# A change to a kernel

A Trainium2 kernel in raw Bass. Each change is traced through the code before it is run; then its result is given, and at the end why.

## The inputs

From the reference program:

~~~python
kernel_name = 'mk_recurrent_d1_jaxref_r4_a6d66e'
_drawn_inputs = setup_inputs
def setup_inputs(seed: int=0):
    np.random.seed(seed)
    _w = jnp.asarray
    def _L0_attn_setup():
        import jax, jax.numpy as jnp
        import numpy as np
        THETA = 10000.0
        def _rope_tables(seq_len, dk, dtype):
            pos = jnp.arange(seq_len, dtype=jnp.float32)[:, None]
            k = jnp.arange(dk // 2, dtype=jnp.float32)[None, :]
            angle = pos / THETA ** (2.0 * k / dk)
            return (jnp.sin(angle).astype(dtype), jnp.cos(angle).astype(dtype))
        def _apply_rope(t, sin, cos):
            even = t[..., 0::2]
            odd = t[..., 1::2]
            even_out = even * cos - odd * sin
            odd_out = even * sin + odd * cos
            out = jnp.stack([even_out, odd_out], axis=-1)
            return out.reshape(t.shape)
        key = jax.random.key(seed)
        ks = jax.random.split(key, 5)
        b, s, d = (2, 512, 256)
        std = np.sqrt(2.0 / (d + d))
        return {'x': jax.random.normal(ks[0], (b, s, d), dtype=jnp.float32), 'wq': jax.random.normal(ks[1], (d, d), dtype=jnp.float32) * std, 'wk': jax.random.normal(ks[2], (d, d), dtype=jnp.float32) * std, 'wv': jax.random.normal(ks[3], (d, d), dtype=jnp.float32) * std, 'wo': jax.random.normal(ks[4], (d, d), dtype=jnp.float32) * std}
    _L0_attn_in = _L0_attn_setup()
    def _L0_ffn_setup():
        import jax, jax.numpy as jnp
        import numpy as np
        DIM = 256
        HIDDEN = 768
        SCALE = 1.0 / 127.0
        def _dequant(w_int, dtype):
            return w_int.astype(dtype) * jnp.asarray(SCALE, dtype)
        key = jax.random.key(seed)
        k_x, k_g, k_u, k_d = jax.random.split(key, 4)
        x = jax.random.normal(k_x, (4, 512, DIM), dtype=jnp.float32)
        w_gate = jax.random.randint(k_g, (HIDDEN, DIM), -127, 128, dtype=jnp.int32)
        w_up = jax.random.randint(k_u, (HIDDEN, DIM), -127, 128, dtype=jnp.int32)
        w_down = jax.random.randint(k_d, (DIM, HIDDEN), -127, 128, dtype=jnp.int32)
        return {'x': x, 'w_gate': w_gate, 'w_up': w_up, 'w_down': w_down}
    _L0_ffn_in = _L0_ffn_setup()
    _d = {'L0_attn_x': _L0_attn_in['x'], 'L0_attn_wq': _L0_attn_in['wq'], 'L0_attn_wk': _L0_attn_in['wk'], 'L0_attn_wv': _L0_attn_in['wv'], 'L0_attn_wo': _L0_attn_in['wo'], 'L0_ffn_w_gate': _L0_ffn_in['w_gate'], 'L0_ffn_w_up': _L0_ffn_in['w_up'], 'L0_ffn_w_down': _L0_ffn_in['w_down']}
    _x0 = _d['L0_attn_x']
    _d['L0_attn_x'] = jax.random.normal(jax.random.fold_in(jax.random.key(seed), 1), (8, 1024, 256), dtype=_x0.dtype)
    del _x0
    return _d
def setup_inputs(seed=0):
    import zlib
    import numpy as np
    out = dict(_drawn_inputs(seed))
    spreads = {}
    factors = {}
    for name, (base, spread) in spreads.items():
        noise = np.random.default_rng([zlib.crc32(name.encode()), seed]).standard_normal(out[name].shape)
        drawn = base * np.exp(spread * noise) if base else spread * noise
        out[name] = jnp.asarray(drawn.astype(out[name].dtype))
    for name, factor in factors.items():
        out[name] = (out[name] * factor).astype(out[name].dtype)
    return out
~~~

## The kernel

This version passes the check below. Parts that the changes do not touch are left out, as marked.

~~~python
import concourse.bass as bass
from concourse import mybir
from contextlib import ExitStack
F32 = mybir.dt.float32
F16 = mybir.dt.float16
BF16 = mybir.dt.bfloat16
I32 = mybir.dt.int32
ACT = mybir.ActivationFunctionType
ALU = mybir.AluOpType
AX = mybir.AxisListType
P = 128
B, S, D = 8, 1024, 256
H, DK = 16, 16
# ... lines 14 to 17 left out
KD = D // P
MH = HID // P
CH = 512
CT = CH // P
HALVES = S // CH
PAIRS = DK // 2
GH = 4
NG = H // GH
QB = S // P
# ... lines 27 to 33 left out
SLOTS = 3
# ... lines 35 to 42 left out
        self.sem = ctx.enter_context(nc.semaphore(name))
# ... lines 44 to 47 left out
    def after(self, step, count=None):
# ... lines 49 to 51 left out
def wait(eng, stage, step, count=None):
    eng.wait_ge(stage.sem, stage.after(step, count))
def hold(eng, sem):
    eng.sem_inc(sem, 1)
def earlier(step, n):
    return step[0], step[1] - n
class Chain:
    def __init__(self, eng, sem):
        self.eng, self.sem, self.n = eng, sem, 0
# ... lines 61 to 64 left out
def project_phase(nc, ps, keep, x, wq, wk, wv, wo, w_gate, w_up, w_down, cs, scratch):
    q_parts_d, k_parts_d, v_d, gate_d = scratch
    ident, identh, woT, gs, g_st = keep["ident"], keep["identh"], keep["woT"], keep["gs"], keep["g_st"]
    pick, future, exp_table, s_c = keep["pick"], keep["future"], keep["exp_table"], keep["s_c"]
    ctx = ExitStack()
    with ctx:
        sb = lambda n, s, d: ctx.enter_context(nc.sbuf_tensor(n, s, d))
        sem = lambda n: ctx.enter_context(nc.semaphore(n))
# ... lines 73 to 106 left out
        t_pe, t_hi, t_lo = stage("t_pe", 1), stage("t_hi", 1), stage("t_lo", 1)
# ... lines 108 to 140 left out
        def normalise(dve, step):
            c = step[1] % HALVES
            wait(dve, x_hi, earlier(step, 1))
            wait(dve, x_lo, earlier(step, 1))
            wait(dve, ln_rs, step)
            for a in range(CT):
                ins = dve.tensor_scalar(xn[:, a], xs[:, c, a], mv[:, a, 0:1], rstd[:, a:a + 1],
                                        ALU.subtract, ALU.mult)
            ins.then_inc(ln_xn.sem, 1)
# ... lines 150 to 256 left out
                ch(dve.tensor_tensor(keep["oscale"][:, :], winv[:, 2:3], winv[:, 3:4], ALU.mult))
# ... lines 258 to 320 left out
        with nc.Block() as block:
# ... lines 322 to 358 left out
            def low_part(eng, step, i):
                wait(eng, rot_add, step, i + 1)
                wait(eng, part_hi, step, i + 1)
                eng.tensor_tensor(parts[i][step[1]][:, 1], rr[i][:, :, :], parts[i][step[1]][:, 0],
                                  ALU.subtract).then_inc(part_lo[i].sem, 1)
            def low(eng, step, m):
                if m in (0, LOW_POOL):
                    wait(eng, down_pe, earlier(step, 1))
                wait(eng, hid_hi, step, m + 1)
                eng.tensor_tensor(hl[:, m], h32[:, m % NH], hh[:, m], ALU.subtract).then_inc((lo_pool if m < LOW_POOL else lo_dve).sem, 1)
# ... lines 369 to 371 left out
            def _(dve):
                for s in (t_lo, rot_mul, hid, part_lo[0], lo_dve):
                    s.start(dve)
                def take_low(step):
                    wait(dve, t_pe, step)
                    dve.tensor_copy(xTl.rearrange("p k s -> p (k s)")[:, :], ps[:, T0 + 1, :].bitcast(F16)).then_inc(t_lo.sem, 1)
                dve.wait_ge(s_const, 16)
                def rotate(step, i, pe_stage):
                    c = step[1]
                    wait(dve, rot_add, earlier(step, 1), i + 1)
# ... lines 382 to 386 left out
                def hidden(step, m):
# ... lines 388 to 391 left out
                    dve.scalar_tensor_tensor(out=h32[:, m % NH], in0=ps[:, FFN[m] + 1, :], scalar=QSCALE * HSCALE,
                                             in1=sg[:, m % NH], op0=ALU.mult, op1=ALU.mult).then_inc(hid.sem, 1)
# ... lines 394 to 413 left out
            def _(pool):
# ... lines 415 to 432 left out
                def rotated(step, i):
                    wait(pool, part_hi, earlier(step, 1), i + 1)
                    wait(pool, part_lo[i], earlier(step, 1))
                    wait(pool, rot_mul, step, i + 1)
                    pool.tensor_tensor(rr[i][:, :, :], tq[i][:, :, 0, :], tq[i][:, :, 1, :], ALU.add).then_inc(rot_add.sem, 1)
# ... lines 438 to 450 left out
            def _(act):
                for s in (t_hi, part_hi, v_act, silu, hid_hi, gate_act):
                    s.start(act)
                def take_high(step):
                    wait(act, t_pe, step)
                    act.activation(xTh.rearrange("p k s -> p (k s)")[:, :], ps[:, T0, :].bitcast(F16), ACT.Copy).then_inc(t_hi.sem, 1)
                def high_part(step, i):
                    wait(act, qk_st, earlier(step, 2))
                    wait(act, rot_add, step, i + 1)
                    act.activation(parts[i][step[1]][:, 0], rr[i][:, :, :], ACT.Copy).then_inc(part_hi.sem, 1)
                def values(step):
                    wait(act, v_st, earlier(step, 1))
                    wait(act, v_pe, step)
                    act.activation(vs[:, :, :, 0:DK].rearrange("p a h v -> p (a h) v"),
                                   ps[:, V0:V0 + 2, :].rearrange("p c (h v) -> p (c h) v", v=DK),
                                   ACT.Copy).then_inc(v_act.sem, 1)
                def gate(step, m):
# ... lines 468 to 470 left out
                    act.activation(sg[:, m % NH], ps[:, FFN[m], :], ACT.Silu, scale=QSCALE).then_inc(silu.sem, 1)
                def high(step, m):
                    if m == 0:
                        wait(act, down_pe, earlier(step, 1))
                    wait(act, hid, step, m + 1)
                    act.activation(hh[:, m], h32[:, m % NH], ACT.Copy).then_inc(hid_hi.sem, 1)
                take_high((0, 0))
                def chunk(step, more):
# ... lines 479 to 498 left out
                    wait(act, g_st, earlier(step, 2))
                    for j in range(2):
                        wait(act, down_pe, step, j + 1)
                        act.activation(gs[:, step[1], 2 * j:2 * j + 2].rearrange("p a d -> p (a d)"), ps[:, V0 + j, :],
                                       ACT.Silu, scale=QSCALE / HSCALE).then_inc(gate_act.sem, 1)
                over_batches(act, chunk)
            @block.tensor
            def _(pe):
                for s in (q_pe, k_pe, v_pe, gu_pe, down_pe):
                    s.start(pe)
                def transposes(step):
                    wait(pe, t_lo, earlier(step, 1))
                    wait(pe, t_hi, earlier(step, 1))
# ... lines 512 to 520 left out
                def chunk(step, more):
                    wait(pe, t_hi, step)
                    wait(pe, t_lo, step)
                    products = ((xTh, 0), (xTl, 0), (xTh, 1))
                    terms = [(kd, xx, wp) for kd in range(KD) for xx, wp in products]
                    for i, done in enumerate((q_pe, k_pe)):
                        wait(pe, hid, earlier(step, 1), (MH, MH - 1)[i])
# ... lines 528 to 532 left out
                    wait(pe, gate_act, earlier(step, 1))
# ... lines 534 to 577 left out
def key_units():
    units = []
    for c in range(S // CH):
        for kb in range((c + 1) * CT):
            lo = max(kb * P, c * CH)
# ... lines 583 to 592 left out
    for qb, lo, slot in ((1, 0, 0), (5, CH, 1), (6, CH, 1), (2, 0, 0)):
        units.append((slot, [(j, qb, lo, 2 * P) for j in range(PAIR)]))
    for (q0, lo0), (q1, lo1), slot in (((0, 0), (4, CH), 1), ((2, 2 * P), (6, 6 * P), 2)):
        units.append((slot, [(j, q, lo, P) for j in range(PAIR) for q, lo in ((q0, lo0), (q1, lo1))]))
# ... lines 597 to 607 left out
def attention_phase(nc, ps, keep, x, scratch, out):
    q_parts_d, k_parts_d, v_d, gate_d = scratch
    ident, identh, woT, escale, oscale = (keep[n] for n in ("ident", "identh", "woT", "escale", "oscale"))
    pick, future, exp_table, s_c = keep["pick"], keep["future"], keep["exp_table"], keep["s_c"]
    MAXU, EXPU = query_units(), key_units()
# ... lines 613 to 618 stand in the diff
    ctx = ExitStack()
    with ctx:
        sb = lambda n, s, d: ctx.enter_context(nc.sbuf_tensor(n, s, d))
        sem = lambda n: ctx.enter_context(nc.semaphore(n))
        stage = lambda n, k: Stage(ctx, nc, n, k, NG)
        for g in range(1, NG):
# ... lines 625 to 629 left out
        mxp = [sb(f"mxp{i}", [P, GH, QB, SLOTS_Q], F32) for i in range(2)]
        mxa = [sb(f"mxa{i}", [P, GH * QB], F32) for i in range(2)]
        mneg = sb("mneg", [GH * QB, P], F32)
        mp = sb("mp", [GH * QB, MAXROWS, P], F16)
# ... lines 634 to 648 stand in the diff
        mx_join, mx_t, mx_neg, mx_parts = stage("mx_join", 1), stage("mx_t", 1), stage("mx_neg", 1), stage("mx_parts", MAXROWS)
        mx_ld = stage("mx_ld", 16 * 2 * MAXROWS)
        st_pe, expo, causal = stage("st_pe", NU), stage("expo", NU), stage("causal", ND)
        pv_pe, o_act, o_pe = stage("pv_pe", NSTEP), stage("o_act", 2), stage("o_pe", 2)
        o_rec, o_norm = stage("o_rec", 2), stage("o_norm", 2)
        o_ld = [sem(f"o_ld{c}") for c in range(HALVES)]
        t_hi, t_lo, t_tr, t_ev, t_wo, t_out, t_mul, t_add = (Stage(ctx, nc, n, 1, QB) for n in (
            "ta_hi", "ta_lo", "t_tr", "t_ev", "t_wo", "t_out", "t_mul", "t_add"))
        o_st = [Stage(ctx, nc, f"o_st{c}", 16, 1) for c in range(HALVES)]
# ... lines 658 to 661 left out
        x_v, gate_v, out_v = halves(x), halves(gate_d), halves(out)
        def nth(step, n):
            b, g = step
            d = (g + n) // NG
            return (b + d if d else b), (g + n) % NG
        def ahead(step, n):
            b, g = step
            return not isinstance(b, int) or b * NG + g + n < B * NG
# ... lines 670 to 677 left out
        def slot_of(turn):
            return 2 * (turn % SLOTS)
        ORDER = "EMEMEMEMEMEMEMEMEMEMEEMEEMEEMEMEMEMEM-M"
        E_TURN, M_TURN = ([t for t, kind in enumerate(ORDER) if kind == k] for k in "EM")
        TURNS = len(ORDER)
        assert TURNS % SLOTS == 0 and len(E_TURN) == NU and len(M_TURN) == NM
        def wait_slot(pe, step, turn):
            while True:
                turn -= SLOTS
                if turn < 0 and step == (0, 0):
                    ms, u = first_maxima[turn]
                    wait(pe, max_dve, ms, u + 1)
                    return
                if turn < 0:
                    step, turn = nth(step, -1), turn + TURNS
                if ORDER[turn] == "E":
                    wait(pe, expo, step, E_TURN.index(turn) + 1)
                    return
                todo = maxima_of(step)
                if ORDER[turn] == "M" and M_TURN.index(turn) < len(todo):
                    ms, u = todo[M_TURN.index(turn)]
# ... lines 699 to 714 stand in the diff
                return (CT if c else 0) + kb if c else kb
            last_of = {}
            for u in range(NU):
                last_of[key_step(u)] = u
            V_AT = (9, 13, 15, 15, 20, 23, 26, 34, 37, TURNS + 1, TURNS + 3, TURNS + 7)
            late = [s for s in range(NSTEP) if V_AT[s] >= TURNS]
            TAKE1, OUT1, NORM1 = 3, 17, 9
            TAKE0, OUT0, NORM0 = 8, 23, 10
# ... lines 723 to 728 stand in the diff
            def _(sp):
                mx_ld.start(sp)
                for s in o_st:
# ... lines 732 to 736 left out
                def load_max(step):
                    g = step[1]
                    wait(sp, st_pe, earlier(step, NG))
# ... lines 740 to 751 left out
                def load_output(b, c):
                    if isinstance(b, int) and b == 0 and c == 0:
                        wait(sp, g_st, (B - 1, HALVES - 1))
                    wait(sp, t_add, (b - 1, (c + 1) * CT - 1))
                    sp.dma_start(gt[:, c], gate_v[b, c]).then_inc(o_ld[c], 16)
                    sp.dma_start(xt[:, c], x_v[b, c]).then_inc(o_ld[c], 16)
                def store_output(b, c):
                    wait(sp, t_add, (b, (c + 1) * CT - 1))
                    sp.dma_start(out_v[b, c], zt[:, c]).then_inc(o_st[c].sem, 16)
                def group(step, prev):
                    b, g = step
                    if ahead(step, 3):
                        wait(sp, st_pe, earlier(step, 1))
                        load_stacks(sp, keep, parts_d, nth(step, 3))
                    if prev:
                        if ahead(step, 1):
                            wait(sp, pv_pe, nth(step, -1))
                            load_v(nth(step, 1))
                    before = output_tiles((b, 1))[0]
                    if g == 1 and before:
                        load_output(b - 1, 1)
                    if g == NG - 1:
                        if before:
                            store_output(b - 1, 0)
                        load_output(b, 0)
                    if ahead(step, 1):
# ... lines 778 to 790 stand in the diff
                    s.start(pool)
                for g in range(1, NG):
                    ins = pool.memset(ks[g][:, :, :], MAX_UNIT)
                ins.then_inc(s_cl, 1)
                def split_max(step):
                    wait(pool, mx_ld, earlier(step, 1))
                    wait(pool, mx_neg, step)
                    hold(pool, s_held)
                    pool.tensor_scalar(mp[:, 0], mneg[:, :], 1.0, 0.0, ALU.mult, ALU.add).then_inc(mx_parts.sem, 1)
                    wait(pool, mx_parts, step, 1)
                    pool.tensor_tensor(mp[:, 1], mneg[:, :], mp[:, 0], ALU.subtract).then_inc(mx_parts.sem, 1)
                def mask(step, n):
                    kb, lo, w, hs = EXPU[diag_units[n]]
                    s = key_step(diag_units[n])
                    blk = pr[s % PROBS].rearrange("p (t j) s -> p t j s", t=2)[:, :, hs[0]:hs[-1] + 1, 0:P]
                    wait(pool, expo, step, diag_units[n] + 1)
                    hold(pool, s_held)
                    pool.affine_select(out=blk, in_=blk, compare_op=ALU.is_ge, fill=0.0, base=0,
                                       pattern=[[0, 2], [0, len(hs)], [1, P]], channel_multiplier=-1).then_inc(causal.sem, 1)
                def split_tile(tile):
# ... lines 811 to 830 stand in the diff
                    for u in range(NU):
                        if u == SPLIT_AT and ahead(step, 1):
                            split_max(nth(step, 1))
                        if u in diag_units:
                            mask(step, diag_units.index(u))
                        for i in range(2):
                            if u == HALVE[i] and tiles[i]:
# ... lines 838 to 849 stand in the diff
                par, n = step[1] % 2, 2 * len(pieces)
                per = GH * QB // n
                if u == 0:
                    wait(dve, mx_join, earlier(step, 2))
# ... lines 854 to 856 left out
                dve.tensor_reduce(dst, ps[:, slot:slot + 2, :].rearrange("p t (n s) -> p (t n) s", s=w),
                                  axis=AX.X, op=ALU.max).then_inc(max_dve.sem, 1)
            def join_max(dve, step):
                par = step[1] % 2
                wait(dve, mx_t, earlier(step, 2))
                wait(dve, max_dve, step)
                dve.tensor_reduce(mxa[par][:, :], mxp[par].rearrange("p h q s -> p (h q) s"), axis=AX.X,
                                  op=ALU.max).then_inc(mx_join.sem, 1)
            def negate_max(dve, step):
                wait(dve, mx_parts, earlier(step, 1))
                wait(dve, mx_t, step)
                dve.tensor_scalar(mneg[:, :], ps[0:GH * QB, M0, 0:P], -1.0 / MAX_UNIT, None, ALU.mult).then_inc(mx_neg.sem, 1)
            @block.vector
            def _(dve):
# ... lines 871 to 876 left out
                def normalise(step, c):
                    o = ps[:, M0, :].rearrange("p (r v) -> p r v", v=VW)
                    b, g = step
                    if g == 0 and b > 1:
                        wait(dve, t_lo, (b - 2, (c + 1) * CT - 1))
                    wait(dve, o_norm, earlier(step, 1), c + 1)
                    wait(dve, o_pe, step, c + 1)
                    dve.reciprocal(rec[:, c], o[:, :, DK]).then_inc(o_rec.sem, 1)
                    wait(dve, o_rec, step, c + 1)
                    dve.tensor_tensor(an[b % 2][:, c * CT:(c + 1) * CT, g * GH * DK:(g + 1) * GH * DK].rearrange("p q (h e) -> p q h e", e=DK),
                                      o[:, :, 0:DK].rearrange("p (q h) e -> p q h e", h=GH),
                                      rec[:, c].rearrange("p (q h) -> p q h", h=GH).unsqueeze(3).to_broadcast([P, CT, GH, DK]),
                                      ALU.mult).then_inc(o_norm.sem, 1)
# ... lines 890 to 894 left out
                def group(step, prev):
                    todo = maxima_of(step)
                    for n in range(NU):
                        if n < len(todo):
                            ms, u = todo[n]
                            maximum(dve, ms, u, slot_of(M_TURN[n]))
                            if u == NM - 1:
                                join_max(dve, ms)
                        if n == NORM1 and prev:
                            normalise(nth(step, -1), 1)
                        if n == NORM0:
# ... lines 906 to 913 stand in the diff
                    s.start(act)
                act.wait_ge(s_c, 10)
                act.activation(exp_table[:, :], exp_table[:, :], ACT.Exp).then_inc(s_held, 1)
                exp_scale = act.alloc_register("exp_scale")
                act.load(exp_scale, escale[0:1, 0:1].bitcast(I32))
                out_scale = act.alloc_register("out_scale")
                act.load(out_scale, oscale[0:1, 0:1].bitcast(I32))
                def exponentials(step, u):
                    kb, lo, w, hs = EXPU[u]
                    s = key_step(u)
# ... lines 924 to 930 stand in the diff
                def take_output(step, c):
                    wait(act, o_pe, earlier(step, 1), c + 1)
# ... lines 933 to 946 stand in the diff
                        exponentials(step, u)
                        for i in range(2):
                            if u == EV[i] and tiles[i]:
                                take_tile(tiles[i], M0)
                            if u == MUL[i] and tiles[i]:
                                take_product(tiles[i], M0)
                        if u == TAKE1 and prev:
# ... lines 954 to 964 stand in the diff
                    s.start(pe)
                pe.wait_ge(s_c, 9)
                def queries_by_keys(step, u, slot):
# ... lines 968 to 979 left out
                    if any(masked):
                        for half in range(2):
                            for t in range(2):
                                r = slice(t * TILE, (t + 1) * TILE)
                                o = ps[:, slot + t, :].rearrange("p (n s) -> p n s", s=w)[:, :, w - P + half * TILE:w]
                                ins = pe.matmul(o, pick[r, half ^ t, :], future[r, half ^ t, 0:len(pieces), half * TILE:P],
                                                start=False, stop=half == 1, skip_group_check=True)
# ... lines 987 to 996 stand in the diff
                            r = slice(t * TILE, t * TILE + ROWS)
                            ins = pe.matmul(ps[:, slot + t, n * w:(n + 1) * w], ks[g][r, j, kb * P:(kb + 1) * P],
                                            qs[g][r, j, lo:lo + w], start=n == 0, stop=True, skip_group_check=True)
                    ins.then_inc(st_pe.sem, 1)
                def times_v(step, s):
                    b, g = step
                    c = 0 if s < CT else 1
                    kb = s if s < CT else s - CT
                    lo = max(kb * P - c * CH, 0)
                    if s == 0:
                        pe.wait_ge(v_ld[g % 2], b * 32 + 16 * (g // 2) + 16)
                    if kb == 0:
                        wait(pe, o_act, *((step, 1) if c else (earlier(step, 1), 2)))
                    nd = [n for n, u in enumerate(diag_units) if key_step(u) == s]
                    if nd:
                        wait(pe, causal, step, nd[-1] + 1)
                    wait(pe, expo, step, last_of[s] + 1)
                    for j in range(GH):
                        ins = pe.matmul(ps[VW * j:VW * (j + 1), O0, lo:CH], vt[g % 2][:, kb, j, :],
                                        pr[s % PROBS][:, j, 0:CH - lo], start=kb == 0, stop=kb == (c + 1) * CT - 1)
                    ins.then_inc(pv_pe.sem, 1)
                def transpose_max(step):
                    wait(pe, o_norm, earlier(step, 1), 1)
                    wait(pe, mx_join, step)
                    pe.matmul(ps[0:GH * QB, M0, 0:P], mxa[step[1] % 2][:, :], ident[:, :],
                              start=True, stop=True).then_inc(mx_t.sem, 1)
                def transpose_output(step, c, tile=None):
                    if c == 0:
# ... lines 1025 to 1031 stand in the diff
                    for a in range(CT):
                        ins = pe.transpose(ps[:, M0, a * P:(a + 1) * P], ot[:, c, a * P:(a + 1) * P], ident[:, :])
                    ins.then_inc(o_pe.sem, 1)
                def transpose_tile(tile, bank):
                    wait(pe, t_lo, tile)
                    for lo in range(2):
# ... lines 1038 to 1050 stand in the diff
                    if n >= SLOTS:
                        wait(pe, max_dve, first_maxima[n - SLOTS][0], first_maxima[n - SLOTS][1] + 1)
                    queries_by_keys(ms, u, slot_of(n - len(first_maxima)))
                    if (ms, u) == ((0, 0), NM - 1):
                        transpose_max((0, 0))
                pe.wait_ge(s_cl, 1)
                def group(step, prev):
                    todo = maxima_of(step)
                    tiles = output_tiles(step)
                    for n in range(TURNS):
                        if ORDER[n] == "E":
                            keys_by_queries(step, E_TURN.index(n))
                        if ORDER[n] == "M" and M_TURN.index(n) < len(todo):
                            wait_slot(pe, step, n)
                            queries_by_keys(*todo[M_TURN.index(n)], slot_of(n))
                        for s in range(NSTEP):
                            if V_AT[s] == n:
                                times_v(step, s)
                            if prev and V_AT[s] == n + TURNS:
                                times_v(nth(step, -1), s)
                        if n == TR[0] and tiles[0]:
                            wait(pe, t_out, earlier(tiles[0], 1))
                            transpose_tile(tiles[0], M0)
                        if n == TR[1] and tiles[1]:
                            if ahead(step, 1):
                                wait(pe, mx_neg, nth(step, 1))
                            else:
                                wait(pe, o_norm, step, 1)
                            transpose_tile(tiles[1], M0)
                        for i in range(2):
                            if n == WO[i] and tiles[i]:
                                project_tile(tiles[i], M0)
                        if n == OUT1 and prev:
                            transpose_output(nth(step, -1), 1, tiles[0])
                        if n == OUT0:
# ... lines 1086 to 1105 stand in the diff
    k_parts_d = nc.dram_tensor("k_parts_d", [B, PARTS * 2 * P, S], F16).ap()
    v_d = nc.dram_tensor("v_d", [B, QB, P, H * VW], F32).ap()
    gate_d = nc.dram_tensor("gate_d", [B, S, D], F32).ap()
    with ExitStack() as ctx:
        ps = ctx.enter_context(nc.psum_tensor("ps", [P, 8, 512], F32))
        keep = {"ident": ctx.enter_context(nc.sbuf_tensor("ident", [P, P], F32)),
                "identh": ctx.enter_context(nc.sbuf_tensor("identh", [P, P], F16)),
                "woT": ctx.enter_context(nc.sbuf_tensor("woT", [P, 2, KD, D], F16)),
                "oscale": ctx.enter_context(nc.sbuf_tensor("oscale", [P, 1], F32)),
                "pick": ctx.enter_context(nc.sbuf_tensor("pick", [P, 2, P], BF16)),
                "future": ctx.enter_context(nc.sbuf_tensor("future", [P, 2, 4, P], BF16)),
                "exp_table": ctx.enter_context(nc.sbuf_tensor("exp_table", [1, 1], F32)),
                "s_c": ctx.enter_context(nc.semaphore("s_c")),
                "escale": ctx.enter_context(nc.sbuf_tensor("escale", [P, 1], F32)),
                "gs": ctx.enter_context(nc.sbuf_tensor("gs", [P, HALVES, CT, D], F32)),
                "qs": [ctx.enter_context(nc.sbuf_tensor("qs0", [P, PAIR, S], F16))],
                "ks": [ctx.enter_context(nc.sbuf_tensor("ks0", [P, PAIR, S], F16))],
                "qk_ld": [ctx.enter_context(nc.semaphore(f"qk_ld{g}")) for g in range(NG)],
# ... lines 1124 to 1148 left out
~~~

## The check

Each version is built for the chip and then run in the instruction-level simulator with its race detector on. The run must end, and the outputs must be finite and agree with the reference within bounds. A version can fail by a data race, a semaphore race, a deadlock, NaN or inf, wrong values, a read of memory that it has not written, or a refusal by the build. The simulator fills memory that was never written with NaN and refuses most reads of bytes that still belong to an earlier tile.

## Change 1, to the kernel above

~~~diff
--- before.py
+++ after.py
@@ -613,6 +613,7 @@
     NM, NU = len(MAXU), len(EXPU)
     SHIFT = 8
     PROBS = 4
+    TILES = 4
     NSTEP = sum((c + 1) * CT for c in range(S // CH))
     diag_units = [u for u, (kb, lo, w, hs) in enumerate(EXPU) if lo == kb * P]
     ND = len(diag_units)
@@ -634,15 +635,17 @@
         ot = sb("ot", [P, 2, CH], F32)
         rec = sb("rec", [P, 2, CT * GH], F32)
         an = [sb(f"an{i}", [P, QB, D], F32) for i in range(2)]
-        ah = sb("ah", [P, 2, 2, D], F16)
+        ah = sb("ah", [P, TILES, 2, D], F16)
         gt = sb("gt", [P, HALVES, CT, D], F32)
         xt = sb("xt", [P, HALVES, CT, D], F32)
         zt = sb("zt", [P, HALVES, CT, D], F32)
-        ws = sb("ws", [P, 2, D], F32)
-        yt = sb("yt", [P, 2, D], F32)
-        aT = sb("aT", [P, 2, 2, KD, P], F16)
+        ws = sb("ws", [P, TILES, D], F32)
+        yt = sb("yt", [P, TILES, D], F32)
+        aT = sb("aT", [P, TILES, 2, KD, P], F16)
         s_held = sem("s_held2")
         s_cl = sem("s_cl")
+        s_end = [sem(f"s_end{i}") for i in range(2)]
+        s_stored = sem("s_stored")
         s_unfilled = sem("s_unfilled")
         v_ld = [sem(f"v_ld{g}") for g in range(2)]
         max_pe, max_dve = stage("max_pe", NM), stage("max_dve", NM)
@@ -699,16 +702,24 @@
                     wait(pe, max_dve, ms, u + 1)
                     return
         with nc.Block() as block:
-            def over_groups(group):
+            LAST = B - 1, NG - 1
+            def over_groups(group, last_group):
                 for b in range(B):
                     for g in range(NG):
-                        group((b, g), (b, g) != (0, 0))
+                        if (b, g) == LAST:
+                            last_group(LAST, nth(LAST, -1))
+                        else:
+                            group((b, g), (b, g) != (0, 0))
             def output_tiles(step):
                 b, g = step
                 tiles = ((b - 2, QB - 1), (b - 1, 0)) if g == 0 else ((b - 1, 2 * g - 1), (b - 1, 2 * g))
                 return [None if isinstance(t[0], int) and t[0] < 0 else t for t in tiles]
-            last_tiles = [(B - 2, QB - 1)] + [(B - 1, t) for t in range(QB)]
-            TILE_BANKS = SLOTS
+            last_tiles = [(B - 2, t) for t in range(2 * (NG - 1) - 1, QB)] + [(B - 1, t) for t in range(CT)]
+            end_tiles = [(B - 1, t) for t in range(CT, QB)]
+            def score_slot(step, u):
+                return 2 * (u % 2) if step == LAST else slot_of(E_TURN[u])
+            def tile_bank(i):
+                return 2 * (SLOTS - 1) + i % 2
             def key_step(u):
                 kb, lo, w, hs = EXPU[u]
                 c = lo // CH
@@ -723,6 +734,10 @@
             MAXT, NEG, SPLIT_AT = 27, 11, 16
             HALVE, ADD = (0, 9), (8, 19)
             TR, EV, WO, MUL = (5, 29), (2, 16), (7, 32), (7, 17)
+            V_BEFORE, V_LAST = (0, 1, 1), (3, 5, 6, 7, 9, 11, 13, 15, 17, 19, NU, NU)
+            TR_LAST, WO_LAST = (2, 5, 8, 12, 13, 16, 17), (4, 7, 10, 14, 15, 18, 19)
+            OUT1_LAST, OUT0_LAST, TAKE1_LAST, TAKE0_LAST = 4, 9, 2, 8
+            HALVE_LAST, ADD_LAST = (-1, 1, 5, 11, 11, 12, 13), (6, 8, 10, 14, 15, 17, 19)
             def step_before(step, s, n):
                 return (step, s - n + 1) if s >= n else (earlier(step, 1), NSTEP + s - n + 1)
             @block.sync
@@ -778,13 +793,16 @@
                         load_max(nth(step, 1))
                     if g == 0 and output_tiles(step)[0]:
                         store_output(b - 2, 1)
-                over_groups(group)
+                over_groups(group, group)
                 store_output(B - 2, 1)
                 load_output(B - 1, 1)
-                for c in range(HALVES):
-                    store_output(B - 1, c)
-                for c in range(HALVES):
-                    wait(sp, o_st[c], (B - 1, 0))
+                store_output(B - 1, 0)
+                for i, (b, t) in enumerate(end_tiles):
+                    sp.wait_ge(s_end[i % 2], i // 2 + 1)
+                    sp.dma_start(out_v[b, 1][:, t % CT], zt[:, 1, t % CT]).then_inc(s_stored, 16)
+                wait(sp, o_st[0], (B - 1, 0))
+                wait(sp, o_st[1], (B - 2, 0))
+                sp.wait_ge(s_stored, 16 * len(end_tiles))
             @block.gpsimd
             def _(pool):
                 for s in (mx_parts, causal, t_hi, t_lo, t_mul, t_add):
@@ -811,20 +829,24 @@
                     b, t = tile
                     src = an[b % 2][:, t]
                     wait(pool, o_norm, (b, NG - 1), t // CT + 1)
-                    wait(pool, t_tr, earlier(tile, 2))
-                    pool.tensor_scalar(ah[:, t % 2, 0], src, 1.0, 0.0, ALU.mult, ALU.add).then_inc(t_hi.sem, 1)
+                    wait(pool, t_tr, earlier(tile, TILES))
+                    pool.tensor_scalar(ah[:, t % TILES, 0], src, 1.0, 0.0, ALU.mult, ALU.add).then_inc(t_hi.sem, 1)
                     wait(pool, t_hi, tile)
-                    pool.tensor_tensor(ah[:, t % 2, 1], src, ah[:, t % 2, 0], ALU.subtract).then_inc(t_lo.sem, 1)
+                    pool.tensor_tensor(ah[:, t % TILES, 1], src, ah[:, t % TILES, 0], ALU.subtract).then_inc(t_lo.sem, 1)
+                def add_gated(tile):
+                    b, t = tile
+                    c = t // CT
+                    wait(pool, o_st[c], (b - 1, 0))
+                    wait(pool, t_mul, tile)
+                    return pool.tensor_tensor(zt[:, c, t % CT], yt[:, t % TILES], xt[:, c, t % CT], ALU.add)
                 def add_tile(tile):
                     b, t = tile
                     c = t // CT
                     if t % CT == 0:
                         pool.wait_ge(o_ld[c], b * 32 + 32)
                     wait(pool, t_out, tile)
-                    pool.tensor_tensor(yt[:, t % 2], ws[:, t % 2], gt[:, c, t % CT], ALU.mult).then_inc(t_mul.sem, 1)
-                    wait(pool, o_st[c], (b - 1, 0))
-                    wait(pool, t_mul, tile)
-                    pool.tensor_tensor(zt[:, c, t % CT], yt[:, t % 2], xt[:, c, t % CT], ALU.add).then_inc(t_add.sem, 1)
+                    pool.tensor_tensor(yt[:, t % TILES], ws[:, t % TILES], gt[:, c, t % CT], ALU.mult).then_inc(t_mul.sem, 1)
+                    add_gated(tile).then_inc(t_add.sem, 1)
                 split_max((0, 0))
                 def group(step, prev):
                     tiles = output_tiles(step)
@@ -838,12 +860,20 @@
                                 split_tile(tiles[i])
                             if u == ADD[i] and tiles[i]:
                                 add_tile(tiles[i])
-                over_groups(group)
-                for i, tile in enumerate(last_tiles):
-                    split_tile(tile)
-                    if i:
-                        add_tile(last_tiles[i - 1])
-                add_tile(last_tiles[-1])
+                def last_group(step, prev):
+                    split_tile(last_tiles[0])
+                    for u in range(NU):
+                        if u in diag_units:
+                            mask(step, diag_units.index(u))
+                        for i, tile in enumerate(last_tiles):
+                            if u == HALVE_LAST[i]:
+                                split_tile(tile)
+                            if u == ADD_LAST[i]:
+                                add_gated(tile).then_inc(t_add.sem, 1)
+                over_groups(group, last_group)
+                for i, tile in enumerate(end_tiles):
+                    if i % 2 == 0:
+                        add_gated(tile).then_inc(s_end[0], 1)
             def maximum(dve, step, u, slot):
                 at, pieces = MAXU[u]
                 j, qb, lo, w = pieces[0]
@@ -906,8 +936,61 @@
                             normalise(step, 0)
                         if n == NEG and ahead(step, 1):
                             negate_max(dve, nth(step, 1))
-                over_groups(group)
-                normalise((B - 1, NG - 1), 1)
+                def take_tile(tile, bank):
+                    wait(dve, t_ev, earlier(tile, 1))
+                    wait(dve, t_wo, earlier(tile, TILES))
+                    wait(dve, t_tr, tile)
+                    dve.tensor_copy(aT[:, tile[1] % TILES].rearrange("p l k t -> p (l k t)"),
+                                    ps[:, bank, 0:D].bitcast(F16)).then_inc(t_ev.sem, 1)
+                def gate_product(tile, bank):
+                    b, t = tile
+                    c = t // CT
+                    if t % CT == 0 or tile == last_tiles[0]:
+                        dve.wait_ge(o_ld[c], b * 32 + 32)
+                    wait(dve, t_mul, earlier(tile, 1))
+                    wait(dve, t_add, earlier(tile, TILES))
+                    wait(dve, t_wo, tile)
+                    dve.scalar_tensor_tensor(out=yt[:, t % TILES], in0=ps[:, bank, D:2 * D], scalar=oscale[:, 0:1], in1=gt[:, c, t % CT],
+                                             op0=ALU.mult, op1=ALU.mult).then_inc(t_mul.sem, 1)
+                def split_tile(tile):
+                    b, t = tile
+                    src = an[b % 2][:, t]
+                    wait(dve, t_lo, earlier(tile, 1))
+                    wait(dve, t_tr, earlier(tile, TILES))
+                    wait(dve, o_norm, LAST)
+                    dve.tensor_copy(ah[:, t % TILES, 0], src).then_inc(t_hi.sem, 1)
+                    wait(dve, t_hi, tile)
+                    dve.tensor_tensor(ah[:, t % TILES, 1], src, ah[:, t % TILES, 0], ALU.subtract).then_inc(t_lo.sem, 1)
+                def last_group(step, prev):
+                    take = lambda i: take_tile(last_tiles[i], tile_bank(i))
+                    product = lambda i: gate_product(last_tiles[i], tile_bank(i))
+                    take(0)
+                    product(0)
+                    normalise(prev, 1)
+                    take(1)
+                    product(1)
+                    take(2)
+                    normalise(step, 0)
+                    product(2)
+                    take(3)
+                    take(4)
+                    product(3)
+                    product(4)
+                    take(5)
+                    take(6)
+                    product(5)
+                    product(6)
+                    normalise(step, 1)
+                over_groups(group, last_group)
+                for tile in end_tiles:
+                    split_tile(tile)
+                for i, tile in enumerate(end_tiles):
+                    b, t = tile
+                    gate_product(tile, i)
+                    if i % 2:
+                        wait(dve, t_mul, tile)
+                        wait(dve, o_st[1], (b - 1, 0))
+                        dve.tensor_tensor(zt[:, 1, t % CT], yt[:, t % TILES], xt[:, 1, t % CT], ALU.add).then_inc(s_end[1], 1)
             @block.scalar
             def _(act):
                 for s in (expo, o_act, t_ev, t_out):
@@ -924,7 +1007,7 @@
                     prev = step_before(step, s, PROBS)
                     wait(act, pv_pe, *prev)
                     wait(act, st_pe, step, u + 1)
-                    slot = slot_of(E_TURN[u])
+                    slot = score_slot(step, u)
                     act.activation(pr[s % PROBS].rearrange("p (t j) s -> p t j s", t=2)[:, :, hs[0]:hs[-1] + 1, 0:w],
                                    ps[:, slot:slot + 2, 0:w * len(hs)].rearrange("p t (j s) -> p t j s", s=w),
                                    ACT.Exp, scale=exp_scale).then_inc(expo.sem, 1)
@@ -933,14 +1016,14 @@
                     wait(act, pv_pe, step, CT if c == 0 else NSTEP)
                     act.activation(ot[:, c], ps[:, O0, :], ACT.Copy).then_inc(o_act.sem, 1)
                 def take_tile(tile, bank):
-                    wait(act, t_wo, earlier(tile, 2))
+                    wait(act, t_wo, earlier(tile, TILES))
                     wait(act, t_tr, tile)
-                    act.activation(aT[:, tile[1] % 2], ps[:, bank, 0:D].bitcast(F16).rearrange("p (l k t) -> p l k t", l=2, k=KD),
+                    act.activation(aT[:, tile[1] % TILES], ps[:, bank, 0:D].bitcast(F16).rearrange("p (l k t) -> p l k t", l=2, k=KD),
                                    ACT.Copy).then_inc(t_ev.sem, 1)
                 def take_product(tile, bank):
-                    wait(act, t_mul, earlier(tile, 2))
+                    wait(act, t_mul, earlier(tile, TILES))
                     wait(act, t_wo, tile)
-                    act.activation(ws[:, tile[1] % 2], ps[:, bank, D:2 * D], ACT.Copy, scale=out_scale).then_inc(t_out.sem, 1)
+                    act.activation(ws[:, tile[1] % TILES], ps[:, bank, D:2 * D], ACT.Copy, scale=out_scale).then_inc(t_out.sem, 1)
                 def group(step, prev):
                     tiles = output_tiles(step)
                     for u in range(NU):
@@ -954,11 +1037,18 @@
                             take_output(nth(step, -1), 1)
                         if u == TAKE0:
                             take_output(step, 0)
-                over_groups(group)
-                take_output((B - 1, NG - 1), 1)
-                for i, tile in enumerate(last_tiles):
-                    take_tile(tile, slot_of(i))
-                    take_product(tile, slot_of(i))
+                def last_group(step, prev):
+                    for u in range(NU):
+                        exponentials(step, u)
+                        if u == TAKE1_LAST:
+                            take_output(prev, 1)
+                        if u == TAKE0_LAST:
+                            take_output(step, 0)
+                    take_output(step, 1)
+                over_groups(group, last_group)
+                for i, tile in enumerate(end_tiles):
+                    wait(act, t_ev, earlier(tile, 1))
+                    take_tile(tile, i)
             @block.tensor
             def _(pe):
                 for s in (max_pe, mx_t, st_pe, pv_pe, o_pe, t_tr, t_wo):
@@ -987,10 +1077,15 @@
                     ins.then_inc(max_pe.sem, 1)
                 def keys_by_queries(step, u):
                     kb, lo, w, hs = EXPU[u]
-                    g, slot = step[1], slot_of(E_TURN[u])
+                    g, slot = step[1], score_slot(step, u)
                     if u == 0:
                         wait(pe, mx_ld, step)
-                    wait_slot(pe, step, E_TURN[u])
+                    if step != LAST:
+                        wait_slot(pe, step, E_TURN[u])
+                    elif u < 2:
+                        wait_slot(pe, step, u)
+                    else:
+                        wait(pe, expo, step, u - 1)
                     hold(pe, s_held)
                     for n, j in enumerate(hs):
                         for t in range(2):
@@ -1025,7 +1120,7 @@
                         wait(pe, o_norm, earlier(step, 1))
                     elif tile:
                         wait(pe, t_out, tile)
-                    else:
+                    elif ahead(step, 1):
                         wait(pe, mx_neg, nth(step, 1))
                     wait(pe, o_norm, step, c)
                     wait(pe, o_act, step, c + 1)
@@ -1038,13 +1133,13 @@
                         for kd in range(KD):
                             o = (lo * KD + kd) * P
                             ins = pe.transpose(ps[:, bank, 0:D].bitcast(F16)[:, o:o + P],
-                                               ah[:, tile[1] % 2, lo, kd * P:(kd + 1) * P], identh[:, :])
+                                               ah[:, tile[1] % TILES, lo, kd * P:(kd + 1) * P], identh[:, :])
                     ins.then_inc(t_tr.sem, 1)
                 def project_tile(tile, bank):
                     wait(pe, t_ev, tile)
                     terms = [(kd, al, wl) for kd in range(KD) for al, wl in ((0, 0), (1, 0), (0, 1))]
                     for n, (kd, al, wl) in enumerate(terms):
-                        ins = pe.matmul(ps[:, bank, D:2 * D], aT[:, tile[1] % 2, al, kd, :], woT[:, wl, kd, :],
+                        ins = pe.matmul(ps[:, bank, D:2 * D], aT[:, tile[1] % TILES, al, kd, :], woT[:, wl, kd, :],
                                         start=n == 0, stop=n == len(terms) - 1)
                     ins.then_inc(t_wo.sem, 1)
                 for n, (ms, u) in enumerate(first_maxima):
@@ -1086,20 +1181,39 @@
                             transpose_output(step, 0)
                         if n == MAXT and ahead(step, 1):
                             transpose_max(nth(step, 1))
-                over_groups(group)
-                for s in late:
-                    times_v((B - 1, NG - 1), s)
-                def next_tile(i):
-                    if i >= TILE_BANKS:
-                        wait(pe, t_out, last_tiles[i - TILE_BANKS])
-                    transpose_tile(last_tiles[i], slot_of(i))
-                wait(pe, max_dve, (B - 1, NG - 1))
-                next_tile(0)
-                transpose_output((B - 1, NG - 1), 1, output_tiles((B - 1, NG - 1))[1])
-                for i in range(len(last_tiles)):
-                    if i + 1 < len(last_tiles):
-                        next_tile(i + 1)
-                    project_tile(last_tiles[i], slot_of(i))
+                def last_group(step, prev):
+                    for u in range(NU):
+                        keys_by_queries(step, u)
+                        for n, s in enumerate(late):
+                            if V_BEFORE[n] == u:
+                                times_v(prev, s)
+                        for s in range(NSTEP):
+                            if V_LAST[s] == u:
+                                times_v(step, s)
+                        for i, tile in enumerate(last_tiles):
+                            if u == TR_LAST[i]:
+                                if i < 2:
+                                    wait_slot(pe, step, SLOTS - 1)
+                                else:
+                                    wait(pe, t_mul, last_tiles[i - 2])
+                                transpose_tile(tile, tile_bank(i))
+                            if u == WO_LAST[i]:
+                                project_tile(tile, tile_bank(i))
+                        if u == OUT1_LAST:
+                            transpose_output(prev, 1, output_tiles(prev)[1])
+                        if u == OUT0_LAST:
+                            transpose_output(step, 0)
+                    for s in range(NSTEP):
+                        if V_LAST[s] == NU:
+                            times_v(step, s)
+                    transpose_output(step, 1)
+                over_groups(group, last_group)
+                wait(pe, expo, LAST)
+                for i, tile in enumerate(end_tiles):
+                    transpose_tile(tile, i)
+                    if i:
+                        project_tile(end_tiles[i - 1], i - 1)
+                project_tile(end_tiles[-1], len(end_tiles) - 1)
 def program(nc, x, wq, wk, wv, wo, w_gate, w_up, w_down, cs, out):
     nc.disable_value_cache = True
     q_parts_d = nc.dram_tensor("q_parts_d", [B, PARTS * 2 * P, S], F16).ap()
~~~

### Trace

1. Hunks in order.
 - `TILES = 4`; `ah`, `ws`, `yt`, `aT` go from 2 to 4 tile slots; semaphores `s_end[0..1]` and `s_stored` are new.
 - `over_groups` takes a `last_group` for `LAST = (7, 3)`; `last_tiles` is redrawn; `end_tiles`, `score_slot` and `tile_bank` are new.
 - New tables `V_BEFORE`, `V_LAST`, `TR_LAST`, `WO_LAST`, `OUT*_LAST`, `TAKE*_LAST`, `HALVE_LAST`, `ADD_LAST`.
 - SP tail: half 1 of batch 7 is stored tile by tile.
 - Pool: modulus 4, `add_gated`, a last group, even end tiles.
 - DVE: `take_tile`, `gate_product`, `split_tile`, a last group, an end.
 - ACT: `score_slot`, modulus 4, a last group, end takes.
 - PE: slot waits, `elif ahead`, modulus 4, a last group, an end.

2. Constants. `ORDER` has 39 characters, with 20 E and 18 M, so NU = 20 and TURNS = 39. NSTEP = 4 + 8 = 12. `V_AT` of at least 39 gives `late` = 9, 10, 11, matching the three entries of `V_BEFORE`. The body of `key_units` is partly left out; two units for w above 256 and one otherwise gives 20, with `last_of` = 1,3,4,5,7,9,11,13,15,17,18,19. `V_LAST` = 3,5,6,7,9,11,13,15,17,19,20,20 lies after each.
 `last_tiles` = (6,5),(6,6),(6,7),(7,0)..(7,3), seven entries; `end_tiles` = (7,4)..(7,7). Group (7,2) handles (6,3),(6,4). No tile is skipped or doubled.

3. Space. Each of `ah`, `ws`, `yt`, `aT` grows by 2 KiB per partition, 8 KiB in all. The visible attention buffers (`an` 16, `gt`/`xt`/`zt` 24, stacks about 32, `pr` about 32 KiB and smaller ones) stay far below the limit.

4. Score slots in LAST. Can u = 0 overwrite banks still being read? `wait_slot(pe, step, 0)` goes to turn -3, hence (7,2) turn 36, an M on slot 0. If absent from `todo` it goes to turn 33, an E also on slot 0. u = 1 goes to turn 37, '-', then 34, then 31, all slot 2. `score_slot` gives 0 and 2, so both agree. For u >= 2, `wait(pe, expo, step, u - 1)` means exponentials 0..u-2 are complete, and u-2 is the last reader of that slot.
 Tiles 0 and 1 use banks 4 and 5; `wait_slot(pe, step, SLOTS - 1)` reaches turn 38 or 35, slot 4.

5. Tile banks. `tile_bank(i)` is 4 or 5. `transpose_tile` i >= 2 waits `t_mul` of tile i-2, whose `gate_product` is the last reader of that bank. `project_tile` waits `t_ev`, incremented by the DVE copy of the same bank, and `gate_product` waits `t_wo`. The Trainium skill's PSUM page makes same-bank access by two engines an error even on disjoint columns; here each bank has one user at a time.

6. Bank M0. `transpose_output(prev, 1, output_tiles(prev)[1])` waits `t_out` of (6,4), the last ACT reader of M0. `transpose_output(LAST, 0)` waits the full `o_norm` of (7,2). For c = 1, `elif ahead(step, 1)` is false, yet `wait(pe, o_norm, step, c)` with c = 1 covers `normalise(step, 0)`, the last reader. No `mx_neg` remains for LAST to wait on.

7. Does the last group deadlock? PE at u = 0 does late step 9, at u = 1 steps 10 and 11. ACT exponential u = 2 (s = 1) needs `pv_pe` 10, issued after u = 0; u = 5 (s = 3) needs 12, issued after u = 1. u = 6 needs step 0, placed at u = 3. Step 0 needs `o_act(prev, 2)`, given by ACT after its u = 2. Step 4, at PE u = 9, needs `take_output(step, 0)` after ACT u = 8, which needs steps 0..3, done at PE u = 7. Exponentials 16, 18 and 19 need 6, 7 and 8 steps, placed at 11, 13 and 15.

8. DVE against PE. TR = 2,5,8,12,13,16,17 and WO = 4,7,10,14,15,18,19. DVE runs take0, product0, normalise(prev,1), take1, product1, take2, normalise(step,0), product2, take3, take4, product3, product4, take5, take6, product5, product6, normalise(step,1). OUT1 at 4 follows WO0; OUT0 at 9 follows TR2, and WO2 at 10 comes before product2. TR3 needs product1 (WO 7); TR4 needs product2 (WO 10); TR5 needs product3 (WO 14); TR6 needs product4 (WO 15). Every predecessor is earlier on PE.

9. Pool against both. Splits of (7,0),(7,1) at u = 11 need `o_norm(LAST, 1)`, so OUT0 at PE u = 9. PE to that point needs masks only of units 0..5, already done. Add 3 at Pool u = 14 holds mask 15 until WO3 at PE u = 14; step 8, needing that mask, is at u = 17. Add 5 at Pool u = 17 waits for WO5 at PE u = 18, while step 9 needs mask 17, issued before that add. Masks 18 and 19 precede add 6, which needs WO6 at u = 19; steps 10 and 11 come after. No cycle appears.

10. Slot reuse. `yt[t % 4]`: DVE waits `t_add` of tile t-4; for product6 that is (6,7), Pool's add at u = 10. `aT`: `t_wo` of t-4. `ah`: `t_tr` of t-4. `ws`: `t_mul` of t-4. The moduli match in every writer and reader shown.

11. Semaphores with a changed owner. `t_ev` passes ACT to DVE to ACT; `t_mul` passes Pool to DVE; `t_hi`/`t_lo` pass Pool to DVE. Could increments cross? `wait(dve, t_ev, earlier(tile, 1))`, `wait(dve, t_mul, earlier(tile, 1))`, `wait(dve, t_lo, earlier(tile, 1))` and ACT's `wait(act, t_ev, earlier(tile, 1))` order each hand-over. End adds raise `s_end`, one engine per semaphore, and leave `t_add` alone.

12. Loads. Product0 waits `o_ld[1]` >= 224; (7,0) waits `o_ld[0]` >= 256; (7,4) waits `o_ld[1]` >= 256. `load_output(7, 1)` waits `t_add` (6,7), after DVE's read of `gt` and Pool's read of `xt`. Pool's `xt` reads in `add_gated` follow through `t_mul`.

13. End. `wait(pe, expo, LAST)` frees banks 0..3, one per tile. DVE splits wait `o_norm` LAST and `t_tr` of (7,0)..(7,3). ACT takes; DVE gates. Odd tiles add on DVE after `wait(dve, t_mul, tile)` and `o_st[1]` of batch 6, which is the wait the skill's Vector page demands for a same-engine read after write. Each store waits `s_end[i % 2]` at i // 2 + 1; `s_stored` is read only at its total, 64, so the DMA page's partial-count trap does not arise.

14. Operands. `scalar_tensor_tensor` takes one PSUM tensor, one SBUF tensor and `oscale[:, 0:1]`, fp32 on all 128 partitions, written in the first phase over `[:, :]`. The `tensor_copy` moves 512 F16 into 2·2·128 = 512. Both are legal, and the scale matches ACT's `out_scale`.

15. Weighing. No fault was found. The riskiest new access is the PE transpose into banks 4 and 5 while DVE and ACT work elsewhere; `wait(pe, t_mul, last_tiles[i - 2])` closes it. The remaining doubt is in left-out lines such as `maxima_of` and `Stage.start`. The forecast is a pass.

Verdict before the run: it passes the check (chance of passing: 84 in 100).

### Result

The version passed the check. It also gave the right result on a Trainium2 chip.

## Why change 1 passed

A near version failed with a data race:

~~~text
RaceCondition: Single-core race (core 0)
WRITE(yt) without proper synchronization with prior op READ(yt) which is Pool instruction #869, but this WRITE is only synchronized with Pool instructions through #868.
Prior Instruction I-5381 :  PL TensorTensor wait:S[t_mul]>=70 out=[dt.float32@zt_set+768:[[2048, 128], [1, 256]]] in=[dt.float32@yt_set+768:[[1024, 128], [1, 256]], dt.float32@xt_set+768:[[2048, 128], [1, 256]]] op=AluOpType.add  update:S[t_add]++1
[cut]
~~~

From that version to this one:

~~~diff
--- before.py
+++ after.py
@@ -949,4 +949,5 @@
                         dve.wait_ge(o_ld[c], b * 32 + 32)
                     wait(dve, t_mul, earlier(tile, 1))
+                    wait(dve, t_add, earlier(tile, TILES))
                     wait(dve, t_wo, tile)
                     dve.scalar_tensor_tensor(out=yt[:, t % TILES], in0=ps[:, bank, D:2 * D], scalar=oscale[:, 0:1], in1=gt[:, c, t % CT],
~~~

In the last group and the tail, `yt` passes from one engine to two. DVE writes it in `gate_product`, and Pool reads it in `add_gated`. Slot `t % TILES` returns after four tiles, so the overwrite must follow Pool's read. `wait(dve, t_add, earlier(tile, TILES))` ensures this, because Pool's add raises `t_add` on completion.

The near version lacks exactly that line. Its message gives Pool's read as `yt_set+768`, which is slot 3, paired with `zt_set+768`, which is half 0, tile 3. The pair is likely the add of (7,3) against the DVE product of (7,7); the writing instruction is cut, and the base inside `t_mul>=70` is not printed.

The remaining waits do not cover that read. `wait(dve, t_mul, earlier(tile, 1))` concerns (7,6), which DVE gated itself. The add of (7,3) is issued at u = 19, after the last mask. That mask reaches DVE through PE's `causal` wait and `o_pe`, which likely explains "only synchronized with Pool instructions through #868" while the add is #869. Earlier reuses can be covered by later Pool work such as `split_tile`.

The deciding rule, that a cross-engine overwrite needs a semaphore reached from the read, comes from the message and from the skill's statement that engines are synchronised only through semaphores. The message is the race detector's in the simulator; no run of the near version on the chip is shown.

The trace in hindsight. The forecast was right. Step 10 decided it: "`yt[t % 4]`: DVE waits `t_add` of tile t-4" is the line the near version lacks. Its example, product6 over (6,7), is recounted correctly, but it did not work the tail pair (7,7) over (7,3), the likely pair of the message. Step 15 instead ranked the transposes into banks 4 and 5 as riskiest.

Step 2's unit list and step 3's stack and `pr` sizes rest partly on left-out lines, as does the base of each `Stage`. The pass, in the simulator and on the chip, settles the doubt about `maxima_of` and `Stage.start` for this version.

To carry over. When a change moves the writer of a rotating buffer to another engine while the reader stays, look for a wait on the reader's completion one full rotation back. Check it on the final tiles, where no later work of the reader's engine supplies the order.
